# Spreading the Pool-engine product tiles across the TensorE schedule of layers 1, 2 and 0

A Trainium2 kernel in raw Bass, reviewed for correctness before it was run.

## The reference

~~~python
import numpy as np
import jax
import jax.numpy as jnp
def _softmax(x, axis=-1):
    return jax.nn.softmax(x, axis=axis)
def _gelu(x):
    return jax.nn.gelu(x, approximate=True)
def _silu(x):
    return jax.nn.silu(x)
def _sigmoid(x):
    return jax.nn.sigmoid(x)
def _layernorm(x, axis=-1, eps=1e-05):
    m = jnp.mean(x, axis=axis, keepdims=True)
    v = jnp.var(x, axis=axis, keepdims=True)
    return (x - m) / jnp.sqrt(v + eps)
def _scatter_add(tgt, idx, src, axis=0):
    return tgt.at[idx].add(src)
def _segment_sum(src, seg, n):
    return jax.ops.segment_sum(src, seg, n)
kernel_name = 'mk_dlrm_tower_d1_rec_r8_290ecc'
def setup_inputs(seed: int=0):
    np.random.seed(seed)
    _w = jnp.asarray
    def _rec_inputs():
        import jax
        import jax.numpy as jnp
        _tk = jax.random.key(seed)
        dense_ctx = jax.random.normal(jax.random.fold_in(_tk, 190), (2048, 16), jnp.float32)
        ids = jnp.stack([jax.random.randint(jax.random.fold_in(_tk, 200 + f), (2048,), 0, v, jnp.int32) for f, v in enumerate([125000, 12500, 1000, 1250, 12500, 1000, 1250, 12500, 1250, 12500, 1250, 1250, 1250, 125000, 1250, 12500, 12500, 125000, 12500, 1250, 1000, 12500, 1000, 125000, 12500, 125000, 12500, 1250, 12500, 1000, 125000, 125000])], axis=1)
        tbl_0 = 0.05 * jax.random.normal(jax.random.fold_in(_tk, 500 + 0), (125000, 16), jnp.float32)
        tbl_1 = 0.05 * jax.random.normal(jax.random.fold_in(_tk, 500 + 1), (12500, 16), jnp.float32)
        tbl_2 = 0.05 * jax.random.normal(jax.random.fold_in(_tk, 500 + 2), (1000, 16), jnp.float32)
        tbl_3 = 0.05 * jax.random.normal(jax.random.fold_in(_tk, 500 + 3), (1250, 16), jnp.float32)
        tbl_4 = 0.05 * jax.random.normal(jax.random.fold_in(_tk, 500 + 4), (12500, 16), jnp.float32)
        tbl_5 = 0.05 * jax.random.normal(jax.random.fold_in(_tk, 500 + 5), (1000, 16), jnp.float32)
        tbl_6 = 0.05 * jax.random.normal(jax.random.fold_in(_tk, 500 + 6), (1250, 16), jnp.float32)
        tbl_7 = 0.05 * jax.random.normal(jax.random.fold_in(_tk, 500 + 7), (12500, 16), jnp.float32)
        tbl_8 = 0.05 * jax.random.normal(jax.random.fold_in(_tk, 500 + 8), (1250, 16), jnp.float32)
        tbl_9 = 0.05 * jax.random.normal(jax.random.fold_in(_tk, 500 + 9), (12500, 16), jnp.float32)
        tbl_10 = 0.05 * jax.random.normal(jax.random.fold_in(_tk, 500 + 10), (1250, 16), jnp.float32)
        tbl_11 = 0.05 * jax.random.normal(jax.random.fold_in(_tk, 500 + 11), (1250, 16), jnp.float32)
        tbl_12 = 0.05 * jax.random.normal(jax.random.fold_in(_tk, 500 + 12), (1250, 16), jnp.float32)
        tbl_13 = 0.05 * jax.random.normal(jax.random.fold_in(_tk, 500 + 13), (125000, 16), jnp.float32)
        tbl_14 = 0.05 * jax.random.normal(jax.random.fold_in(_tk, 500 + 14), (1250, 16), jnp.float32)
        tbl_15 = 0.05 * jax.random.normal(jax.random.fold_in(_tk, 500 + 15), (12500, 16), jnp.float32)
        tbl_16 = 0.05 * jax.random.normal(jax.random.fold_in(_tk, 500 + 16), (12500, 16), jnp.float32)
        tbl_17 = 0.05 * jax.random.normal(jax.random.fold_in(_tk, 500 + 17), (125000, 16), jnp.float32)
        tbl_18 = 0.05 * jax.random.normal(jax.random.fold_in(_tk, 500 + 18), (12500, 16), jnp.float32)
        tbl_19 = 0.05 * jax.random.normal(jax.random.fold_in(_tk, 500 + 19), (1250, 16), jnp.float32)
        tbl_20 = 0.05 * jax.random.normal(jax.random.fold_in(_tk, 500 + 20), (1000, 16), jnp.float32)
        tbl_21 = 0.05 * jax.random.normal(jax.random.fold_in(_tk, 500 + 21), (12500, 16), jnp.float32)
        tbl_22 = 0.05 * jax.random.normal(jax.random.fold_in(_tk, 500 + 22), (1000, 16), jnp.float32)
        tbl_23 = 0.05 * jax.random.normal(jax.random.fold_in(_tk, 500 + 23), (125000, 16), jnp.float32)
        tbl_24 = 0.05 * jax.random.normal(jax.random.fold_in(_tk, 500 + 24), (12500, 16), jnp.float32)
        tbl_25 = 0.05 * jax.random.normal(jax.random.fold_in(_tk, 500 + 25), (125000, 16), jnp.float32)
        tbl_26 = 0.05 * jax.random.normal(jax.random.fold_in(_tk, 500 + 26), (12500, 16), jnp.float32)
        tbl_27 = 0.05 * jax.random.normal(jax.random.fold_in(_tk, 500 + 27), (1250, 16), jnp.float32)
        tbl_28 = 0.05 * jax.random.normal(jax.random.fold_in(_tk, 500 + 28), (12500, 16), jnp.float32)
        tbl_29 = 0.05 * jax.random.normal(jax.random.fold_in(_tk, 500 + 29), (1000, 16), jnp.float32)
        tbl_30 = 0.05 * jax.random.normal(jax.random.fold_in(_tk, 500 + 30), (125000, 16), jnp.float32)
        tbl_31 = 0.05 * jax.random.normal(jax.random.fold_in(_tk, 500 + 31), (125000, 16), jnp.float32)
        _rk = jax.random.fold_in(_tk, 7)
        W_top1 = 0.0693375 * jax.random.normal(jax.random.fold_in(_tk, 801), (208, 512), jnp.float32)
        W_top2 = 0.0441942 * jax.random.normal(jax.random.fold_in(_tk, 802), (512, 256), jnp.float32)
        W_top3 = 0.0625 * jax.random.normal(jax.random.fold_in(_tk, 803), (256, 1), jnp.float32)
        b_top1 = jnp.zeros((512,), jnp.float32)
        b_top2 = jnp.zeros((256,), jnp.float32)
        return (dense_ctx, ids, tbl_0, tbl_1, tbl_2, tbl_3, tbl_4, tbl_5, tbl_6, tbl_7, tbl_8, tbl_9, tbl_10, tbl_11, tbl_12, tbl_13, tbl_14, tbl_15, tbl_16, tbl_17, tbl_18, tbl_19, tbl_20, tbl_21, tbl_22, tbl_23, tbl_24, tbl_25, tbl_26, tbl_27, tbl_28, tbl_29, tbl_30, tbl_31, W_top1, b_top1, W_top2, b_top2, W_top3)
    dense_ctx, ids, tbl_0, tbl_1, tbl_2, tbl_3, tbl_4, tbl_5, tbl_6, tbl_7, tbl_8, tbl_9, tbl_10, tbl_11, tbl_12, tbl_13, tbl_14, tbl_15, tbl_16, tbl_17, tbl_18, tbl_19, tbl_20, tbl_21, tbl_22, tbl_23, tbl_24, tbl_25, tbl_26, tbl_27, tbl_28, tbl_29, tbl_30, tbl_31, W_top1, b_top1, W_top2, b_top2, W_top3 = _rec_inputs()
    def _L0_rec_setup():
        import jax, jax.numpy as jnp
        import numpy as np
        B, M, D = (2048, 32, 16)
        LAYERS = [64, 64, 64]
        key = jax.random.key(seed)
        ks = jax.random.split(key, 4)
        inp = {'embeddings': jax.random.normal(ks[0], (B, M, D), dtype=jnp.float32)}
        hk_1 = M
        for i, hk in enumerate(LAYERS):
            scale = (2.0 / (M * hk_1 + hk)) ** 0.5
            inp[f'W{i}'] = jax.random.normal(ks[i + 1], (M, hk_1, hk), dtype=jnp.float32) * scale
            hk_1 = hk
        return inp
    _L0_rec_all = _L0_rec_setup()
    _L0_rec_in = {k: v for k, v in _L0_rec_all.items() if k in ('W0', 'W1', 'W2')}
    del _L0_rec_all
    return {'dense_ctx': dense_ctx, 'ids': ids, 'tbl_0': tbl_0, 'tbl_1': tbl_1, 'tbl_2': tbl_2, 'tbl_3': tbl_3, 'tbl_4': tbl_4, 'tbl_5': tbl_5, 'tbl_6': tbl_6, 'tbl_7': tbl_7, 'tbl_8': tbl_8, 'tbl_9': tbl_9, 'tbl_10': tbl_10, 'tbl_11': tbl_11, 'tbl_12': tbl_12, 'tbl_13': tbl_13, 'tbl_14': tbl_14, 'tbl_15': tbl_15, 'tbl_16': tbl_16, 'tbl_17': tbl_17, 'tbl_18': tbl_18, 'tbl_19': tbl_19, 'tbl_20': tbl_20, 'tbl_21': tbl_21, 'tbl_22': tbl_22, 'tbl_23': tbl_23, 'tbl_24': tbl_24, 'tbl_25': tbl_25, 'tbl_26': tbl_26, 'tbl_27': tbl_27, 'tbl_28': tbl_28, 'tbl_29': tbl_29, 'tbl_30': tbl_30, 'tbl_31': tbl_31, 'W_top1': W_top1, 'b_top1': b_top1, 'W_top2': W_top2, 'b_top2': b_top2, 'W_top3': W_top3, 'L0_rec_W0': _L0_rec_in['W0'], 'L0_rec_W1': _L0_rec_in['W1'], 'L0_rec_W2': _L0_rec_in['W2']}
def reference(dense_ctx, ids, tbl_0, tbl_1, tbl_2, tbl_3, tbl_4, tbl_5, tbl_6, tbl_7, tbl_8, tbl_9, tbl_10, tbl_11, tbl_12, tbl_13, tbl_14, tbl_15, tbl_16, tbl_17, tbl_18, tbl_19, tbl_20, tbl_21, tbl_22, tbl_23, tbl_24, tbl_25, tbl_26, tbl_27, tbl_28, tbl_29, tbl_30, tbl_31, W_top1, b_top1, W_top2, b_top2, W_top3, L0_rec_W0, L0_rec_W1, L0_rec_W2):
    import jax
    import jax.numpy as jnp
    def _L0_rec_ref(embeddings, W0, W1, W2):
        import jax, jax.numpy as jnp
        import numpy as np
        B, M, D = (2048, 32, 16)
        LAYERS = [64, 64, 64]
        x0 = embeddings
        xk = x0
        outs = []
        for W in (W0, W1, W2):
            xk = jax.nn.relu(jnp.einsum('bmd,bhd,mhk->bkd', x0, xk, W))
            outs.append(jnp.sum(xk, axis=2))
        return jnp.concatenate(outs, axis=1)
    e = jnp.stack([tbl_0[ids[:, 0]], tbl_1[ids[:, 1]], tbl_2[ids[:, 2]], tbl_3[ids[:, 3]], tbl_4[ids[:, 4]], tbl_5[ids[:, 5]], tbl_6[ids[:, 6]], tbl_7[ids[:, 7]], tbl_8[ids[:, 8]], tbl_9[ids[:, 9]], tbl_10[ids[:, 10]], tbl_11[ids[:, 11]], tbl_12[ids[:, 12]], tbl_13[ids[:, 13]], tbl_14[ids[:, 14]], tbl_15[ids[:, 15]], tbl_16[ids[:, 16]], tbl_17[ids[:, 17]], tbl_18[ids[:, 18]], tbl_19[ids[:, 19]], tbl_20[ids[:, 20]], tbl_21[ids[:, 21]], tbl_22[ids[:, 22]], tbl_23[ids[:, 23]], tbl_24[ids[:, 24]], tbl_25[ids[:, 25]], tbl_26[ids[:, 26]], tbl_27[ids[:, 27]], tbl_28[ids[:, 28]], tbl_29[ids[:, 29]], tbl_30[ids[:, 30]], tbl_31[ids[:, 31]]], axis=1)
    z = _L0_rec_ref(e, L0_rec_W0, L0_rec_W1, L0_rec_W2)
    z = z.reshape(z.shape[0], -1)
    h = jnp.concatenate([z, dense_ctx], axis=1)
    h = jnp.maximum(h @ W_top1 + b_top1, 0.0)
    h = jnp.maximum(h @ W_top2 + b_top2, 0.0)
    y = h @ W_top3
    return y
_drawn_inputs = setup_inputs
def setup_inputs(seed=0):
    import zlib
    import numpy as np
    out = dict(_drawn_inputs(seed))
    spreads = {'b_top1': (0.0, 2.0), 'b_top2': (0.0, 0.8)}
    factors = {'tbl_0': 8.0,
     'tbl_1': 8.0,
     'tbl_2': 8.0,
     'tbl_3': 8.0,
     'tbl_4': 8.0,
     'tbl_5': 8.0,
     'tbl_6': 8.0,
     'tbl_7': 8.0,
     'tbl_8': 8.0,
     'tbl_9': 8.0,
     'tbl_10': 8.0,
     'tbl_11': 8.0,
     'tbl_12': 8.0,
     'tbl_13': 8.0,
     'tbl_14': 8.0,
     'tbl_15': 8.0,
     'tbl_16': 8.0,
     'tbl_17': 8.0,
     'tbl_18': 8.0,
     'tbl_19': 8.0,
     'tbl_20': 8.0,
     'tbl_21': 8.0,
     'tbl_22': 8.0,
     'tbl_23': 8.0,
     'tbl_24': 8.0,
     'tbl_25': 8.0,
     'tbl_26': 8.0,
     'tbl_27': 8.0,
     'tbl_28': 8.0,
     'tbl_29': 8.0,
     'tbl_30': 8.0,
     'tbl_31': 8.0,
     'L0_rec_W0': 3.481,
     'L0_rec_W1': 8.0,
     'L0_rec_W2': 8.0,
     'dense_ctx': 7.345}
    for name, (base, spread) in spreads.items():
        noise = np.random.default_rng([zlib.crc32(name.encode()), seed]).standard_normal(out[name].shape)
        drawn = base * np.exp(spread * noise) if base else spread * noise
        out[name] = jnp.asarray(drawn.astype(out[name].dtype))
    for name, factor in factors.items():
        out[name] = (out[name] * factor).astype(out[name].dtype)
    return out
~~~

## The kernel before

This version passed the check below.

~~~python
import concourse.bass as bass
from concourse import mybir
from contextlib import ExitStack
F32 = mybir.dt.float32
I32 = mybir.dt.int32
ALU = mybir.AluOpType
ACT = mybir.ActivationFunctionType
AX = mybir.AxisListType
P = 128
B, M, D, H = 2048, 32, 16, 64
NLAYER = 3
TILES = B // P
STEPS = 2 * TILES
CH = 512
DC = CH // P
COLS = 2 * CH
MT = M // 2
POOL_MT = {1: 3, 2: 4}
NSHIFT = M // 2
L0_MT = NSHIFT * M // P
GROUP = 4
SLOT_MT = 2
NSLOT = 4
L0_SLOTS = L0_MT // SLOT_MT
SLOT_WIDTHS = {1: (1, 2, 2, 2, 2, 2, 2), 2: (1, 2, 2, 2, 2, 2, 1)}
L12_SLOTS = len(SLOT_WIDTHS[1])
STEP_SLOTS = 2 * L12_SLOTS + L0_SLOTS
TURNS = range(1, TILES // 2 - 2)
FIRST_GATHERS = 28
TR_SLOTS = (2, 4)
SUM_SLOTS = (3, 4, 5)
POOL_SLOT = 2
GROUP_DMAS = GROUP * 2
F1, F2 = 512, 256
ZD = NLAYER * H
EARLY = TILES - CH // P
def following(i, p):
    return (i, 1) if p == 0 else (i + 1, 0)
def is_int(x, *values):
    return isinstance(x, int) and x in values
def slot_of(i, p, layer, k=0):
    s = 2 * i + p
    if layer == 0:
        return k if is_int(s, 0) else L0_SLOTS + (s - 1) * STEP_SLOTS + L12_SLOTS + k
    if layer == 1:
        return L0_SLOTS + s * STEP_SLOTS + k
    between = 0 if is_int(s, STEPS - 1) else L0_SLOTS
    return L0_SLOTS + s * STEP_SLOTS + L12_SLOTS + between + k
def slot_tiles(layer, k):
    return POOL_MT[layer] + sum(SLOT_WIDTHS[layer][:k]), SLOT_WIDTHS[layer][k]
def run_of(i, p, layer):
    s = 2 * i + p
    if layer == 0:
        return 0 if is_int(s, 0) else 3 * s - 1
    if layer == 1:
        return 1 if is_int(s, 0) else 3 * s
    return 3 * s + 2 if is_int(s, STEPS - 1) else 3 * s + 4
def before(i, p):
    return (i, 0) if p == 1 else (i - 1, 1)
def exists(i):
    return not isinstance(i, int) or i < TILES
def gathered_count(i, q):
    return 16 * M // 2 * (i - q + 2)
def all_turns(engine, tile):
    for i in range(2 * TURNS.start):
        tile(i, i % 2)
    with engine.Fori(TURNS.start, TURNS.stop) as j:
        for q in range(2):
            tile(2 * j + q, q)
    for i in range(2 * TURNS.stop, TILES):
        tile(i, i % 2)
def some_tile(i):
    return i if isinstance(i, int) else 1
def slot_buffer(i, p, layer, k):
    return slot_of(some_tile(i), p, layer, k) % NSLOT
def run_parity(i, p, layer):
    return run_of(some_tile(i), p, layer) % 2
def pool_run(i, p, layer):
    return 2 * (2 * i + p) + layer - 1
def cin(nc, dense_t, ids, tables, w_top1, b_top1, w_top2, b_top2, w_top3, w0_pair, w0_swap, w0_diag,
        w1, w2, z_dram, out):
    ctx = ExitStack()
    with ctx:
        def sb(name, shape, dt=F32):
            return ctx.enter_context(nc.sbuf_tensor(name, shape, dt))
        def sem(name):
            return ctx.enter_context(nc.semaphore(name))
        ident = sb("ident", [P, P])
        ids_sb = [sb(f"ids_sb{q}", [P, M], I32) for q in range(2)]
        emb = [sb(f"emb{q}", [P, M, D]) for q in range(2)]
        x0t = [sb(f"x0t{p}", [P, COLS]) for p in range(2)]
        squares = sb("squares", [2 * M, COLS])
        shifted = sb("shifted", [P, L0_MT, COLS])
        rep0 = [sb(f"rep0_{p}", [P, GROUP, COLS]) for p in range(2)]
        rep123 = sb("rep123", [P, MT - GROUP, COLS])
        slots = [sb(f"slot{n}", [P, 2, SLOT_MT, CH]) for n in range(NSLOT)]
        pool_prod = {layer: sb(f"pool_prod{layer}", [P, 2, n, CH]) for layer, n in POOL_MT.items()}
        x_pool = [sb(f"x_pool{p}", [P, 2, CH]) for p in range(2)]
        stacked = [sb(f"stacked{p}", [P, CH]) for p in range(2)]
        zhalf = sb("zhalf", [P, NLAYER, P])
        zfull = [sb(f"zfull{q}", [P, NLAYER, P]) for q in range(2)]
        zother = sb("zother", [P, NLAYER, P])
        z_tile = sb("z_tile", [P, 2, P])
        z_last = sb("z_last", [P, 2, CH])
        w0_sb = sb("w0_sb", [P, L0_MT, H])
        wd_sb = sb("wd_sb", [2 * M, H])
        w12_sb = [sb(f"w{n}_sb", [P, MT, H]) for n in (1, 2)]
        b1_sb = sb("b1_sb", [P, F1 // P])
        b2_sb = sb("b2_sb", [P, F2 // P])
        w0_swap_sb = pool_prod[1][:, 0, 0, 0:L0_MT * H].rearrange("p (j k) -> p j k", j=L0_MT)
        sh = shifted[:, :, :].rearrange("p a b -> p (a b)")
        wt1 = [sh[:, F1 * n:F1 * (n + 1)] for n in range(2)]
        wt2 = sh[:, 4 * F1:4 * F1 + 4 * F2].rearrange("p (t n) -> p t n", t=F1 // P)
        wt3 = sh[:, 4 * F1 + 4 * F2:4 * F1 + 4 * F2 + F2 // P]
        h1 = rep123[:, 0:8, :].rearrange("p a b -> p (a b)").rearrange("p (t n) -> p t n", t=F1 // P)
        z_early = rep0[0][:, 0:3, :].rearrange("p a b -> p (a b)").rearrange("p (l n) -> p l n", l=2)
        h2 = rep123[:, 8:12, :].rearrange("p a b -> p (a b)").rearrange("p (t n) -> p t n", t=F2 // P)
        y_sb = rep0[1][:, 0, 0:CH]
        acc = [ctx.enter_context(nc.psum_tensor(f"acc{n}", [P, CH], F32)) for n in range(NLAYER)]
        x_ps = [ctx.enter_context(nc.psum_tensor(f"x_ps{n}", [P, 2, CH], F32)) for n in range(2)]
        tr = ctx.enter_context(nc.psum_tensor("tr", [P, CH], F32))
        weights_in = sem("weights_in")
        w0_summed = sem("w0_summed")
        ident_made = sem("ident_made")
        ids_in = sem("ids_in")
        gathered = [sem(f"gathered{q}") for q in range(2)]
        transposed = sem("transposed")
        x0_halfway = sem("x0_halfway")
        x0_ready = sem("x0_ready")
        shifted_in = [sem(f"shifted_in{k}") for k in range(L0_SLOTS)]
        rep0_in = [sem(f"rep0_in{p}") for p in range(2)]
        rep_in = [None] + [sem(f"rep{g}_in") for g in (1, 2, 3)]
        slot_full = sem("slot_full")
        slot_used = sem("slot_used")
        pool_full = sem("pool_full")
        pool_used = [None] + [sem(f"pool_used{n}") for n in (1, 2)]
        acc_used = sem("acc_used")
        x_ready = sem("x_ready")
        x_pool_ready = sem("x_pool_ready")
        summed = sem("summed")
        z_summed = sem("z_summed")
        z_moved = sem("z_moved")
        z_ready = sem("z_ready")
        z_stored = sem("z_stored")
        mlp_in = sem("mlp_in")
        mlp_full = sem("mlp_full")
        mlp_out = sem("mlp_out")
        y_stored = sem("y_stored")
        mlp_banks = [tr[:, :], acc[0][:, :], acc[1][:, :], acc[2][:, :]]
        block = ctx.enter_context(nc.Block())
        def rep_tiles(p, t0, n):
            if t0 < GROUP:
                return rep0[p][:, t0:t0 + n, :]
            return rep123[:, t0 - GROUP:t0 - GROUP + n, :]
        @block.sync
        def _(sp):
            def load_ids(i, q):
                sp.dma_start(ids_sb[q][:, :], ids[bass.ts(i, P), :]).then_inc(ids_in, 16)
            def load_shifted(p, k, odds=(0, 1)):
                for j in range(SLOT_MT * k, SLOT_MT * (k + 1)):
                    for g in range(P // M):
                        if g % 2 not in odds:
                            continue
                        q = P // M * j + g + 1 + (P // 2 if g % 2 else 0)
                        sp.dma_start(shifted[M * g:M * g + M, j, :], x0t[p][q:q + M, :])\
                            .then_inc(shifted_in[k], 16)
            def load_group(p, g, signal):
                for m in range(2 * GROUP * g, 2 * GROUP * (g + 1)):
                    lo = H * (m % 2)
                    src = x0t[p][lo + m % M:lo + m % M + 1, :]
                    sp.dma_start(rep_tiles(p, m // 2, 1)[lo:lo + H, 0, :],
                                 src.unsqueeze(1).broadcast_to([1, H, COLS])).then_inc(signal, 16)
            def load_groups123(i, p, before):
                for g in (1, 2, 3):
                    sp.wait_ge(slot_full, slot_of(*before, 2, 2 * g) + 1)
                    load_group(p, g, rep_in[g])
            load_ids(0, 0)
            load_ids(1, 1)
            sp.dma_start(w0_sb[:, :, :], w0_pair).then_inc(weights_in, 16)
            sp.dma_start(w0_swap_sb, w0_swap).then_inc(weights_in, 16)
            for p in range(2):
                sp.dma_start(wd_sb[M * p:M * p + M, :], w0_diag).then_inc(weights_in, 16)
            for n, w in enumerate((w1, w2)):
                sp.dma_start(w12_sb[n][:, :, :], w.rearrange("(t a) h k -> (a h) t k", a=2))\
                    .then_inc(weights_in, 16)
            sp.dma_start(b1_sb[:, :], b_top1.rearrange("(t p) -> p t", p=P),
                         allow_slow_non_contiguous=True).then_inc(weights_in, 16)
            sp.dma_start(b2_sb[:, :], b_top2.rearrange("(t p) -> p t", p=P),
                         allow_slow_non_contiguous=True).then_inc(weights_in, 16)
            sp.dma_start(z_last[H:H + D, 1, :], dense_t[:, P * EARLY:]).then_inc(mlp_in, 16)
            sp.wait_ge(gathered[0], gathered_count(0, 0))
            load_ids(2, 0)
            sp.wait_ge(x0_halfway, 1)
            load_shifted(0, 0, odds=[0])
            sp.wait_ge(x0_ready, 2)
            load_shifted(0, 0, odds=[1])
            load_shifted(0, 1)
            load_group(0, 0, rep0_in[0])
            for g in (1, 2, 3):
                load_group(0, g, rep_in[g])
            sp.wait_ge(x0_ready, 4)
            for k in range(L0_SLOTS):
                sp.wait_ge(slot_full, slot_of(0, 0, 0, k) + 1)
                load_shifted(1, k)
            load_group(1, 0, rep0_in[1])
            def store_z(i):
                sp.wait_ge(z_ready, i + 1)
                sp.dma_start(z_dram[0, :, bass.ts(i, P)], z_tile[:, 0, :]).then_inc(z_stored, 16)
                sp.dma_start(z_dram[1, 0:H, bass.ts(i, P)], z_tile[0:H, 1, :]).then_inc(z_stored, 16)
            def tile(i, q):
                for p in range(2):
                    after = following(i, p)
                    if p == 1 and exists(i + 3):
                        sp.wait_ge(gathered[1 - q], gathered_count(i + 1, 1 - q))
                        load_ids(i + 3, 1 - q)
                    if exists(i + 1):
                        sp.wait_ge(slot_full, slot_of(i, p, 2, 0) + 1)
                        load_shifted(p, 0)
                    if exists(after[0]):
                        load_groups123(*after, (i, p))
                    if exists(i + 1):
                        load_shifted(p, 1)
                    if exists(i + 1):
                        sp.wait_ge(pool_full, pool_run(i, p, 2) + 1)
                        load_group(p, 0, rep0_in[p])
                if not is_int(i, 0, *range(EARLY + 1, TILES)):
                    store_z(i - 1)
            all_turns(sp, tile)
            sp.wait_ge(pool_full, pool_run(TILES - 1, 0, 2) + 1)
            sp.wait_ge(z_stored, 32 * EARLY)
            sp.dma_start(z_early[:, 0, :], z_dram[0, :, 0:P * EARLY]).then_inc(mlp_in, 16)
            sp.dma_start(z_early[0:H, 1, :], z_dram[1, 0:H, 0:P * EARLY]).then_inc(mlp_in, 16)
            sp.dma_start(z_early[H:H + D, 1, :], dense_t[:, 0:P * EARLY]).then_inc(mlp_in, 16)
            sp.dma_start(wt1[0], w_top1[0:2 * H, :]).then_inc(mlp_in, 16)
            sp.dma_start(wt1[1][0:H + D, :], w_top1[2 * H:, :]).then_inc(mlp_in, 16)
            sp.dma_start(wt2, w_top2.rearrange("(t p) n -> p t n", p=P)).then_inc(mlp_in, 16)
            sp.dma_start(wt3, w_top3.rearrange("(t p) o -> p (t o)", p=P),
                         allow_slow_non_contiguous=True).then_inc(mlp_in, 16)
            sp.wait_ge(mlp_out, (B // CH) * (F1 // P + F2 // P) + 1)
            sp.dma_start(out.rearrange("(n c) o -> n (c o)", c=CH), y_sb[0:P:P // (B // CH), :])\
                .then_inc(y_stored, 16)
            sp.wait_ge(y_stored, 16)
        @block.gpsimd
        def _(pool):
            def gather(q, ms):
                for m in ms:
                    nc.gpsimd.indirect_dma_start(
                        emb[q][:, m, :], None, tables[m][:, :],
                        bass.IndirectOffsetOnAxis(ap=ids_sb[q][:, m:m + 1], axis=0),
                    ).then_inc(gathered[q], 16)
            nc.gpsimd.memset(ident[:, :], 0.0).then_inc(ident_made, 1)
            pool.wait_ge(ident_made, 1)
            nc.gpsimd.affine_select(out=ident[:, :], in_=ident[:, :], compare_op=ALU.not_equal, fill=1.0,
                                    base=0, pattern=[[-1, P]], channel_multiplier=1).then_inc(ident_made, 1)
            pool.wait_ge(ids_in, 32)
            gather(0, range(M))
            gather(1, range(FIRST_GATHERS))
            pool.wait_ge(w0_summed, 1)
            def products(i, p, layer):
                run = pool_run(i, p, layer)
                if layer == 1:
                    pool.wait_ge(rep0_in[p], (i + 1) * 16 * GROUP_DMAS)
                pool.wait_ge(x_pool_ready, run + 1)
                if not is_int(2 * i + p, 0):
                    pool.wait_ge(pool_used[layer], 2 * i + p)
                nc.gpsimd.tensor_tensor(
                    pool_prod[layer][:, :, :, :],
                    x_pool[p][:, :, :].unsqueeze(2).broadcast_to([P, 2, POOL_MT[layer], CH]),
                    rep_tiles(p, 0, POOL_MT[layer]).rearrange("p t (c n) -> p c t n", c=2),
                    ALU.mult).then_inc(pool_full, 1)
            def await_next(i):
                pool.wait_ge(ids_in, 16 * (i + 3))
                pool.wait_ge(transposed, 2 * (2 * i + 2))
            def tile(i, q):
                for p in range(2):
                    if p == 0 and exists(i + 2) and not is_int(i, 0):
                        await_next(i)
                    products(i, p, 1)
                    middle = M // 2
                    if is_int(i, 0):
                        middle = M // 2 - (M - FIRST_GATHERS)
                        if p == 0:
                            gather(1, range(FIRST_GATHERS, M))
                            await_next(0)
                    if exists(i + 2):
                        gather(q, range(middle, M) if p else range(middle))
                    products(i, p, 2)
            all_turns(pool, tile)
        @block.vector
        def _(dve):
            def product(i, p, layer, k, x, x0):
                n = slot_of(i, p, layer, k)
                if not is_int(n, *range(NSLOT)):
                    dve.wait_ge(slot_used, n - NSLOT + 1)
                width = x0.shape[1]
                chunks = slice(0, 2)
                if layer == 2 and k == 0:
                    taken = 2 * (2 * (2 * i + p) + layer - 1)
                    dve.wait_ge(x_ready, taken + 1)
                    nc.vector.tensor_tensor(slots[slot_buffer(i, p, layer, k)][:, 0, 0:width, :],
                                            x[:, 0, :].unsqueeze(1).broadcast_to([P, width, CH]),
                                            x0[:, :, 0:CH], ALU.mult)
                    dve.wait_ge(x_ready, taken + 2)
                    chunks = slice(1, 2)
                nc.vector.tensor_tensor(slots[slot_buffer(i, p, layer, k)][:, chunks, 0:width, :],
                                        x[:, chunks, :].unsqueeze(2).broadcast_to(
                                            [P, chunks.stop - chunks.start, width, CH]),
                                        x0.rearrange("p t (c n) -> p c t n", c=2)[:, chunks],
                                        ALU.mult).then_inc(slot_full, 1)
            def layer0(i, p):
                s = 2 * i + p
                dve.wait_ge(x0_ready, 2 * (s + 1))
                for k in range(L0_SLOTS):
                    dve.wait_ge(shifted_in[k], 16 * NSHIFT // L0_SLOTS * (s + 1))
                    product(i, p, 0, k, x0t[p][:, :].rearrange("p (c n) -> p c n", c=2),
                            shifted[:, SLOT_MT * k:SLOT_MT * (k + 1), :])
            def layer12(i, p, layer, ks):
                for k in ks:
                    t, width = slot_tiles(layer, k)
                    if layer == 1:
                        if k == 0:
                            dve.wait_ge(rep0_in[p], (i + 1) * 16 * GROUP_DMAS)
                            dve.wait_ge(x_ready, 4 * (2 * i + p) + 2)
                        for g in (1, 2, 3):
                            if GROUP * g in range(t, t + width):
                                dve.wait_ge(rep_in[g], (2 * i + p + 1) * 16 * GROUP_DMAS)
                    product(i, p, layer, k, x_ps[p][:, :, :], rep_tiles(p, t, width))
            def sum_over_d(i, q, p, layer):
                run = run_of(i, p, layer)
                z = zfull[q] if p else zhalf
                if p == 1 and layer == 0 and not is_int(i, 0, 1):
                    dve.wait_ge(z_ready, i - 1)
                dve.wait_ge(acc_used, run + 1)
                nc.vector.tensor_reduce(z[:, layer, :],
                                        stacked[run_parity(i, p, layer)][:, :].rearrange("p (d b) -> p b d", d=DC),
                                        AX.X, ALU.add).then_inc(summed, 1)
                if p == 1:
                    dve.wait_ge(summed, run + 1)
                    total = nc.vector.tensor_tensor(z[:, layer, :], zhalf[:, layer, :], z[:, layer, :], ALU.add)
                    if layer == 2:
                        total.then_inc(z_summed, 1)
            def add_chunks(i, q):
                dve.wait_ge(z_moved, i + 1)
                if is_int(i, *range(EARLY, TILES)):
                    z, cols = z_last, bass.ts(i - EARLY, P)
                else:
                    z, cols = z_tile, slice(0, P)
                    if not is_int(i, 0):
                        dve.wait_ge(z_stored, 32 * i)
                nc.vector.tensor_tensor(z[0:H, :, cols], zfull[q][0:H, 0:NLAYER:2, :], zother[0:H, 0:NLAYER:2, :],
                                        ALU.add)
                last = nc.vector.tensor_tensor(z[H:P, 0, cols], zfull[q][H:P, 1, :], zother[H:P, 1, :], ALU.add)
                last.then_inc(z_ready, 1)
            dve.wait_ge(weights_in, 16 * 8)
            nc.vector.tensor_tensor(w0_sb[:, 0:L0_MT - 1, :], w0_sb[:, 0:L0_MT - 1, :],
                                    w0_swap_sb[:, 0:L0_MT - 1, :], ALU.add)
            nc.vector.tensor_tensor(w0_sb[0:P - M, L0_MT - 1, :], w0_sb[0:P - M, L0_MT - 1, :],
                                    w0_swap_sb[0:P - M, L0_MT - 1, :], ALU.add).then_inc(w0_summed, 1)
            layer0(0, 0)
            def tile(i, q):
                for p in range(2):
                    after = following(i, p)
                    layer12(i, p, 1, range(L12_SLOTS))
                    if exists(after[0]):
                        layer0(*after)
                    if is_int(2 * i + p, 0):
                        sum_over_d(0, 0, 0, 0)
                    layer12(i, p, 2, range(SUM_SLOTS[0]))
                    if p == 1 and not is_int(i, 0):
                        add_chunks(i - 1, 1 - q)
                    sum_over_d(i, q, p, 1)
                    layer12(i, p, 2, range(SUM_SLOTS[0], SUM_SLOTS[1]))
                    if not is_int(2 * i + p, 0):
                        earlier = before(i, p)
                        sum_over_d(earlier[0], q if p else 1 - q, earlier[1], 2)
                    layer12(i, p, 2, range(SUM_SLOTS[1], SUM_SLOTS[2]))
                    if exists(after[0]):
                        sum_over_d(after[0], 1 - q if p else q, after[1], 0)
                    layer12(i, p, 2, range(SUM_SLOTS[2], L12_SLOTS))
            all_turns(dve, tile)
            sum_over_d(TILES - 1, 1, 1, 2)
            add_chunks(TILES - 1, 1)
        @block.tensor
        def _(pe):
            def transpose(i, q, p, c):
                s = 2 * i + p
                if p == 0 and c == 0:
                    pe.wait_ge(gathered[q], gathered_count(i, q))
                if c == 1 or not is_int(s, 0):
                    pe.wait_ge(x0_ready, 2 * s + c)
                for d in range(DC):
                    last = nc.tensor.transpose(tr[0:M, P * d:P * (d + 1)], emb[q][:, :, (2 * p + c) * DC + d],
                                               ident[:, :])
                last.then_inc(transposed, 1)
            def pair_tile(bank, weight, moving, start, stop):
                for c in range(2):
                    last = nc.tensor.matmul(bank[H * c:H * c + H, :], weight, moving[:, c, :],
                                            start=start, stop=stop)
                return last
            def take_bank(i, p, layer):
                if not is_int(2 * i + p, 0):
                    pe.wait_ge(acc_used, run_of(*before(i, p), layer) + 1)
                return acc[layer]
            def from_slots(i, p, layer, bank, weights, ks):
                for k in ks:
                    pe.wait_ge(slot_full, slot_of(i, p, layer, k) + 1)
                    first, width = slot_tiles(layer, k) if layer else (SLOT_MT * k, SLOT_MT)
                    for j in range(width):
                        last = pair_tile(bank, weights[:, first + j, :],
                                         slots[slot_buffer(i, p, layer, k)][:, :, j, :],
                                         start=layer > 0 and (k, j) == (0, 0),
                                         stop=layer < 2 and first + j == weights.shape[1] - 1)
                    last.then_inc(slot_used, 1)
            def layer0(i, p):
                bank = take_bank(i, p, 0)
                pe.wait_ge(x0_ready, 2 * (2 * i + p + 1))
                pair_tile(bank, wd_sb[M * p:M * p + M, :],
                          squares[M * p:M * p + M, :].rearrange("p (c n) -> p c n", c=2), True, False)
                from_slots(i, p, 0, bank, w0_sb, range(L0_SLOTS))
            def from_pool(i, p, layer, stop):
                pe.wait_ge(pool_full, pool_run(i, p, layer) + 1)
                for t in range(POOL_MT[layer]):
                    last = pair_tile(acc[layer], w12_sb[layer - 1][:, t, :], pool_prod[layer][:, :, t, :], False,
                                     stop and t == POOL_MT[layer] - 1)
                last.then_inc(pool_used[layer], 1)
            def layer1(i, p, next_step):
                bank = take_bank(i, p, 1)
                for k in range(L12_SLOTS):
                    if next_step and k in TR_SLOTS:
                        transpose(*next_step, TR_SLOTS.index(k))
                    if k == POOL_SLOT:
                        from_pool(i, p, 1, stop=False)
                    from_slots(i, p, 1, bank, w12_sb[0], [k])
            def layer2(i, p):
                from_slots(i, p, 2, take_bank(i, p, 2), w12_sb[1], range(L12_SLOTS))
            pe.wait_ge(weights_in, 16 * 8)
            pe.wait_ge(ident_made, 2)
            pe.wait_ge(w0_summed, 1)
            for p in range(2):
                for c in range(2):
                    transpose(0, 0, p, c)
            layer0(0, 0)
            def mlp1(n, t, u):
                cols = slice(CH * n, CH * (n + 1))
                z = z_early[:, :, cols] if n < EARLY * P // CH else z_last
                if u >= 4:
                    pe.wait_ge(mlp_out, u - 3)
                nc.tensor.matmul(mlp_banks[u % 4], wt1[0][:, P * t:P * (t + 1)], z[:, 0, :],
                                 start=True, stop=False)
                nc.tensor.matmul(mlp_banks[u % 4], wt1[1][0:H + D, P * t:P * (t + 1)], z[0:H + D, 1, :],
                                 start=False, stop=True).then_inc(mlp_full, 1)
            def tile(i, q):
                for p in range(2):
                    after = following(i, p)
                    next_but_one = (i + 1, 1 - q, p) if exists(i + 1) else None
                    layer1(i, p, next_but_one)
                    if not is_int(2 * i + p, 0):
                        from_pool(*before(i, p), 2, stop=True)
                    if is_int(2 * i + p, STEPS - 1):
                        pe.wait_ge(mlp_in, 16 * 8)
                        pe.wait_ge(acc_used, run_of(i, p, 0) + 1)
                        for t in range(2):
                            mlp1(0, t, t)
                    if exists(after[0]):
                        layer0(*after)
                    layer2(i, p)
            all_turns(pe, tile)
            from_pool(TILES - 1, 1, 2, stop=True)
            pe.wait_ge(acc_used, NLAYER * STEPS)
            for n in range(B // CH):
                if n == EARLY * P // CH:
                    pe.wait_ge(z_ready, TILES)
                for t in range(2 if n == 0 else 0, F1 // P):
                    mlp1(n, t, F1 // P * n + t)
            u = B // CH * (F1 // P)
            for n in range(B // CH):
                cols = slice(CH * n, CH * (n + 1))
                for t in range(F2 // P):
                    pe.wait_ge(mlp_out, max(u - 3, (n + 1) * (F1 // P)))
                    for q in range(F1 // P):
                        last = nc.tensor.matmul(mlp_banks[u % 4], wt2[:, q, P * t:P * (t + 1)], h1[:, q, cols],
                                                start=(q == 0), stop=(q == F1 // P - 1))
                    last.then_inc(mlp_full, 1)
                    u += 1
            pe.wait_ge(mlp_out, u)
            for q in range(F2 // P):
                for n in range(B // CH):
                    last = nc.tensor.matmul(mlp_banks[0][32 * n:32 * n + 1, :], wt3[:, q:q + 1],
                                            h2[:, q, CH * n:CH * (n + 1)], start=(q == 0), stop=(q == F2 // P - 1))
            last.then_inc(mlp_full, 1)
        @block.scalar
        def _(act):
            def take_x0(i, p):
                s = 2 * i + p
                if not is_int(i, 0):
                    act.wait_ge(rep0_in[p], i * 16 * GROUP_DMAS)
                    for g in (1, 2, 3):
                        act.wait_ge(rep_in[g], (s - 1) * 16 * GROUP_DMAS)
                for c in range(2):
                    cols = slice(CH * c, CH * (c + 1))
                    act.wait_ge(transposed, 2 * s + c + 1)
                    for g in range(P // M):
                        copy = nc.scalar.activation(x0t[p][M * g:M * g + M, cols], tr[0:M, :], ACT.Copy)
                        if (c, g) == (1, 1) and is_int(s, 0):
                            copy.then_inc(x0_halfway, 1)
                    nc.scalar.activation(squares[M * p:M * p + M, cols], tr[0:M, :], ACT.Square)\
                        .then_inc(x0_ready, 1)
            def finish(i, p, layer):
                run = run_of(i, p, layer)
                bank = acc[layer]
                if layer == 2:
                    act.wait_ge(pool_used[2], 2 * i + p + 1)
                else:
                    act.wait_ge(slot_used, slot_of(i, p, layer) + (L12_SLOTS if layer else L0_SLOTS))
                def both_halves(x, c):
                    for half in range(2):
                        last = nc.scalar.activation(x[H * half:H * half + H, c, :],
                                                    bank[H * c:H * c + H, :], ACT.Relu)
                    return last
                if layer < 2:
                    for c in range(2):
                        both_halves(x_ps[p], c).then_inc(x_ready, 1)
                    if layer == 1:
                        act.wait_ge(pool_full, pool_run(i, p, 1) + 1)
                    elif not is_int(i, 0):
                        act.wait_ge(pool_full, pool_run(i - 1, p, 2) + 1)
                    both_halves(x_pool[p], 0)
                    both_halves(x_pool[p], 1).then_inc(x_pool_ready, 1)
                if not is_int(run, 0, 1):
                    act.wait_ge(summed, run - 1)
                nc.scalar.activation(stacked[run_parity(i, p, layer)][:, :], bank[:, :], ACT.Relu)\
                    .then_inc(acc_used, 1)
            take_x0(0, 0)
            take_x0(0, 1)
            finish(0, 0, 0)
            def swap_chunks(i, q):
                act.wait_ge(z_summed, i + 1)
                nc.scalar.activation(zother[0:H, 0:NLAYER:2, :], zfull[q][H:P, 0:NLAYER:2, :], ACT.Copy)
                nc.scalar.activation(zother[H:P, 1, :], zfull[q][0:H, 1, :], ACT.Copy).then_inc(z_moved, 1)
            def tile(i, q):
                for p in range(2):
                    after = following(i, p)
                    if p == 1 and not is_int(i, 0):
                        swap_chunks(i - 1, 1 - q)
                    if exists(i + 1):
                        take_x0(i + 1, p)
                    finish(i, p, 1)
                    if not is_int(2 * i + p, 0):
                        finish(*before(i, p), 2)
                    if exists(after[0]):
                        finish(*after, 0)
            all_turns(act, tile)
            finish(TILES - 1, 1, 2)
            swap_chunks(TILES - 1, 1)
            act.wait_ge(weights_in, 16 * 8)
            act.wait_ge(slot_full, slot_of(TILES - 1, 1, 2) + L12_SLOTS)
            act.wait_ge(pool_full, pool_run(TILES - 1, 1, 2) + 1)
            u = 0
            for bias, hidden, width in ((b1_sb, h1, F1), (b2_sb, h2, F2)):
                for n in range(B // CH):
                    for t in range(width // P):
                        act.wait_ge(mlp_full, u + 1)
                        nc.scalar.activation(hidden[:, t, CH * n:CH * (n + 1)], mlp_banks[u % 4], ACT.Relu,
                                             bias=bias[:, t:t + 1]).then_inc(mlp_out, 1)
                        u += 1
            act.wait_ge(mlp_full, u + 1)
            for n in range(B // CH):
                last = nc.scalar.activation(y_sb[32 * n:32 * n + 1, :], mlp_banks[0][32 * n:32 * n + 1, :], ACT.Copy)
            last.then_inc(mlp_out, 1)
def kernel(**inputs):
    import numpy as np
    import concourse.bacc as bacc
    from concourse import mybir as mb
    from concourse.bass_utils import run_bass_kernel_spmd
    w0 = np.asarray(inputs["L0_rec_W0"])
    m = np.arange(M)[None, :, None]
    shift = (np.arange(P // M)[:, None, None] + 1) + P // M * np.arange(L0_MT)[None, None, :]
    h = (m + shift) % M
    m = np.broadcast_to(m, h.shape)
    named = {
        "dense_t": np.ascontiguousarray(np.asarray(inputs["dense_ctx"]).T),
        "ids": np.ascontiguousarray(inputs["ids"]),
        **{f"tbl_{n}": np.ascontiguousarray(inputs[f"tbl_{n}"]) for n in range(M)},
        **{k: np.ascontiguousarray(inputs[k]) for k in ("W_top1", "b_top1", "W_top2", "b_top2", "W_top3")},
        "w0_pair": np.ascontiguousarray(w0[m, h].reshape(P, L0_MT, H)),
        "w0_swap": np.ascontiguousarray(w0[h, m].reshape(P, L0_MT, H)),
        "w0_diag": np.ascontiguousarray(w0[np.arange(M), np.arange(M)]),
        "W1": np.ascontiguousarray(inputs["L0_rec_W1"]),
        "W2": np.ascontiguousarray(inputs["L0_rec_W2"]),
    }
    nc = bacc.Bacc("TRN2", target_bir_lowering=False, num_devices=1)
    args = {k: nc.dram_tensor(f"in_{k}", a.shape, mb.dt.from_np(a.dtype), kind="ExternalInput").ap()
            for k, a in named.items()}
    z_dram = nc.dram_tensor("z_dram", (2, P, P * EARLY), mb.dt.float32, kind="Internal").ap()
    out = nc.dram_tensor("out_y", (B, 1), mb.dt.float32, kind="ExternalOutput").ap()
    cin(nc, args["dense_t"], args["ids"], [args[f"tbl_{n}"] for n in range(M)], args["W_top1"],
        args["b_top1"], args["W_top2"], args["b_top2"], args["W_top3"], args["w0_pair"], args["w0_swap"],
        args["w0_diag"], args["W1"], args["W2"], z_dram, out)
    r = run_bass_kernel_spmd(nc, [{f"in_{k}": a for k, a in named.items()}], core_ids=[0])
    return r.results[0]["out_y"]
~~~

## The change

The change breaks the consumption of the GpSimd-made products into single tiles, so that TensorE interleaves them with the slots filled by VectorE instead of taking them in one run. Layer 1 takes its three Pool tiles before slots 1, 2 and 3. Layer 2 takes two tiles before its own slots 5 and 6, a third after the next step's layer 1, and the fourth between the two slots of the following layer 0. One wait on `pool_full` precedes the first tile of each product, and one increment of `pool_used` follows the last.

~~~diff
--- before.py
+++ after.py
@@ -28,9 +28,10 @@
 TURNS = range(1, TILES // 2 - 2)
 FIRST_GATHERS = 28
 TR_SLOTS = (2, 4)
 SUM_SLOTS = (3, 4, 5)
-POOL_SLOT = 2
+POOL_SLOTS = {1: {1: (0,), 2: (1,), 3: (2,)}, 2: {5: (0,), 6: (1,)}}
+LATE_POOL = {"after layer 1": (2,), "in layer 0": (3,)}
 GROUP_DMAS = GROUP * 2
 F1, F2 = 512, 256
 ZD = NLAYER * H
 EARLY = TILES - CH // P
@@ -410,30 +411,33 @@
                                          slots[slot_buffer(i, p, layer, k)][:, :, j, :],
                                          start=layer > 0 and (k, j) == (0, 0),
                                          stop=layer < 2 and first + j == weights.shape[1] - 1)
                     last.then_inc(slot_used, 1)
-            def layer0(i, p):
+            def layer0(i, p, between=None):
                 bank = take_bank(i, p, 0)
                 pe.wait_ge(x0_ready, 2 * (2 * i + p + 1))
                 pair_tile(bank, wd_sb[M * p:M * p + M, :],
                           squares[M * p:M * p + M, :].rearrange("p (c n) -> p c n", c=2), True, False)
-                from_slots(i, p, 0, bank, w0_sb, range(L0_SLOTS))
-            def from_pool(i, p, layer, stop):
-                pe.wait_ge(pool_full, pool_run(i, p, layer) + 1)
-                for t in range(POOL_MT[layer]):
+                for k in range(L0_SLOTS):
+                    from_slots(i, p, 0, bank, w0_sb, [k])
+                    if k == 0 and between:
+                        between()
+            def from_pool(i, p, layer, tiles):
+                if 0 in tiles:
+                    pe.wait_ge(pool_full, pool_run(i, p, layer) + 1)
+                for t in tiles:
+                    final = t == POOL_MT[layer] - 1
                     last = pair_tile(acc[layer], w12_sb[layer - 1][:, t, :], pool_prod[layer][:, :, t, :], False,
-                                     stop and t == POOL_MT[layer] - 1)
-                last.then_inc(pool_used[layer], 1)
-            def layer1(i, p, next_step):
-                bank = take_bank(i, p, 1)
+                                     final and layer == 2)
+                    if final:
+                        last.then_inc(pool_used[layer], 1)
+            def layer12(i, p, layer, next_step=None):
+                bank = take_bank(i, p, layer)
                 for k in range(L12_SLOTS):
                     if next_step and k in TR_SLOTS:
                         transpose(*next_step, TR_SLOTS.index(k))
-                    if k == POOL_SLOT:
-                        from_pool(i, p, 1, stop=False)
-                    from_slots(i, p, 1, bank, w12_sb[0], [k])
-            def layer2(i, p):
-                from_slots(i, p, 2, take_bank(i, p, 2), w12_sb[1], range(L12_SLOTS))
+                    from_pool(i, p, layer, POOL_SLOTS[layer].get(k, ()))
+                    from_slots(i, p, layer, bank, w12_sb[layer - 1], [k])
             pe.wait_ge(weights_in, 16 * 8)
             pe.wait_ge(ident_made, 2)
             pe.wait_ge(w0_summed, 1)
             for p in range(2):
@@ -452,21 +456,25 @@
             def tile(i, q):
                 for p in range(2):
                     after = following(i, p)
                     next_but_one = (i + 1, 1 - q, p) if exists(i + 1) else None
-                    layer1(i, p, next_but_one)
+                    layer12(i, p, 1, next_but_one)
                     if not is_int(2 * i + p, 0):
-                        from_pool(*before(i, p), 2, stop=True)
+                        from_pool(*before(i, p), 2, LATE_POOL["after layer 1"])
                     if is_int(2 * i + p, STEPS - 1):
                         pe.wait_ge(mlp_in, 16 * 8)
                         pe.wait_ge(acc_used, run_of(i, p, 0) + 1)
                         for t in range(2):
                             mlp1(0, t, t)
+                    late = () if is_int(2 * i + p, 0) else LATE_POOL["in layer 0"]
                     if exists(after[0]):
-                        layer0(*after)
-                    layer2(i, p)
+                        layer0(*after, between=lambda: from_pool(*before(i, p), 2, late))
+                    else:
+                        from_pool(*before(i, p), 2, late)
+                    layer12(i, p, 2)
             all_turns(pe, tile)
-            from_pool(TILES - 1, 1, 2, stop=True)
+            for tiles in LATE_POOL.values():
+                from_pool(TILES - 1, 1, 2, tiles)
             pe.wait_ge(acc_used, NLAYER * STEPS)
             for n in range(B // CH):
                 if n == EARLY * P // CH:
                     pe.wait_ge(z_ready, TILES)
~~~

## The check

The check is the build for the chip, then a run in the instruction-level simulator with its race detector on. The run must end, and the outputs must be finite and agree with the reference within bounds. The ways it can end:

A. it passes
B. a data race: two accesses to the same memory (SBUF, PSUM or DRAM) that nothing orders, a PSUM bank conflict among them
C. a semaphore race: a wait that different increments can meet, or an increment or clear that is not ordered with a wait and can change what the wait sees
D. deadlock or hang: instructions wait on each other for ever, whether the build finds the cycle, the simulator stops, or the run times out
E. NaN or inf turns up in an output or on the way
F. wrong values: finite, but they differ from the reference by more than the check allows
G. a read of memory that was never written or still holds another tile's data, or an access out of bounds
H. the build refuses the kernel: no space, an operand or instruction that the hardware rules do not allow, or a check of the builder such as low-precision accumulation
I. the chip stops the program with an error

## The review, before the run

Only TensorE's program changes. The questions are whether each Pool tile is taken once, inside its accumulation group, and whether the moved wait and increment close a cycle. Steps are written t = 2i+p.

**Coverage.** `POOL_SLOTS[1]` gives tiles 0, 1, 2, matching `POOL_MT[1]` = 3. Layer 2 takes 0 and 1 in `POOL_SLOTS[2]`, then 2 and 3 from `LATE_POOL`, matching 4. Slot indices run 0..6, so keys 5 and 6 are reached. After the last step the loop over `LATE_POOL.values()` takes tiles 2 and 3 of step 31. Step 31 has no following layer 0, and its `else` branch takes tile 3 of step 30.

**Step 0.** The first late call is guarded, and the second has `late = ()`. An empty tuple neither waits nor issues, so the negative tile from `before(0, 0)` is never used. The lambda is called at once, so it sees the current `i`, `p` and `late`.

**Accumulation flags.** In both layers `start` is on slot 0, tile 0, ahead of every Pool tile. Layer 1 stops in slot 6, after its last Pool tile at slot 3. Layer 2 stops on tile 3, the last matmul into `acc[2]`. The layer 0 group opened in between is in `acc[0]`, another bank. The zero region of its starting matmul, as named in the Trainium skill's PSUM page, therefore never reaches the open group.

**Bank reads.** ScalarE reads `acc[1]` after all seven layer 1 slots are used, which covers the Pool tiles by TensorE program order. It reads `acc[2]` after `act.wait_ge(pool_used[2], 2 * i + p + 1)`, and that increment now sits on tile 3. The next layer 2 takes the bank after `acc_used >= run_of(before) + 1`.

**`pool_prod` reuse.** `pool_full` is awaited only when tile 0 is in the call, and later tiles follow in program order. Pool overwrites the buffer only after `pool_used[layer] >= t`, raised once per step by the final tile. Counts are unchanged.

**Cycle through the later `pool_used[2]`.** This place deserves the least trust. Product (t,2) on Pool needs `pool_used[2] >= t`, which TensorE raises inside `layer0(t+1)`, after slot 0 and before `layer2(t)`.
- That slot needs VectorE's first layer 0 product, written before any layer 2 slot of t. With `NSLOT` = 4 it reuses layer 1 slot 3, already consumed.
- Its bank needs `finish(t,0)`, and x0 needs `take_x0(t+1)`. Both precede ScalarE's wait in `finish(t-1,2)`.
- VectorE waits for `finish(t-1,2)` only after four layer 2 slots. By then it has long written both layer 0 slots.

**Cycle through the earlier `pool_full`.** At slot 5 of `layer2(t)` TensorE waits for product (t,2). That product needs `x_pool_ready` from `finish(t,1)`, which needs layer 1 complete and product (t,1), both past. Pool's `await_next` needs transposes from the preceding step. Slot 1 of layer 1 waits for product (t,1), whose inputs are `finish(t,0)` and a `rep0` load issued in sync step t-2. Neither depends on later layer 1 work. In step 0 Pool issues the last four gathers of tile 1 after that product, which needs nothing from layer 1, so the transpose at slot 2 still gets its rows.

**Last step.** `mlp_in` is awaited before tile 3 of step 30. The sync engine needs only `pool_full` of (30,2) and `z_stored` for tiles 0–11, both earlier. `mlp1` writes `tr` and `acc[0]` after `acc_used >= 93`, past their last readers. `finish(30,2)` gives `acc_used` = 95, which `take_bank` for the last layer 2 wants.

**Loop body.** With symbolic `i`, `is_int` is false and the general path is used. Slot parity is unchanged, since 32 slots per tile is a multiple of 4.

**Numerics.** Only the fp32 summation order moves. Shapes and memory are untouched.

A 93%, B 2%, C 1%, D 2%, E 0.3%, F 1%, G 0.2%, H 0.4%, I 0.1%

Forecast: A

## The result

The version passed the check.

## Why

The build, the simulator run and the race detector accepted the new order. The orderings below are read from the code. None was tested by leaving its line out, so every slip named here is not run. Steps are written t = 2i+p.

**Each tile is taken once.** `POOL_SLOTS` and `LATE_POOL` give layer 1 tiles 0–2 and layer 2 tiles 0–3, which matches `POOL_MT`. Tiles 2 and 3 of step t are consumed during step t+1, and those of step 31 after the last trip. Step 0 has no predecessor: the first late call is guarded, and the second gets `late = ()`, for which `from_pool` neither waits nor issues.

**Accumulation groups.** No Pool tile is keyed to slot 0, so the matmul with `start=layer > 0 and (k, j) == (0, 0)` always precedes them. A Pool tile issued before it would have lost its sum, because a starting matmul overwrites. The layer 2 group stays open across the next step's layer 1 and the first slot of the following layer 0, but those write `acc[1]`, `acc[0]` and, through the transposes, `tr`. On the last step `mlp1` writes `tr` and `acc[0]`. The Trainium skill's PSUM page limits a starting matmul's clear to its own bank and quadrants.

**Readers of the banks.** ScalarE reads `acc[1]` after all seven layer 1 slots are used, with no wait on `pool_used[1]`. This is enough because the Pool tiles sit before slots 1, 2 and 3, ahead of slot 6 in TensorE's program. A tile after slot 6 would have been read too early or raced. `acc[2]` is read after `act.wait_ge(pool_used[2], 2 * i + p + 1)`, and `if final:` puts that increment on tile 3. An increment per call would have released the bank and Pool's buffer early. The next layer 2 takes the bank through `take_bank`.

**The cycle that could have closed.** In TensorE's order, step t runs layer 1 of t, tile 2 of t-1, slot 0 of `layer0(t+1)`, tile 3 of t-1, slot 1 of `layer0(t+1)`, then `layer12(i, p, 2)`.
- Product (t,2) on Pool waits for `pool_used[2]` to reach t, which tile 3 of t-1 raises.
- TensorE first waits for product (t,2) before slot 5 of layer 2, which is later in its program. The increment therefore comes before the wait.
- Moving tile 3 past that wait would also have put it behind `take_bank` of the same layer 2, which needs `finish(t-1,2)` and so that increment: TensorE and ScalarE would have been left waiting on each other.

Slot 0 of `layer0(t+1)` can itself arrive. VectorE writes it before any layer 2 slot of t. Its number is 9+16t, so it needs slot 5+16t free, and that is layer 1's slot 3. Its bank needs `finish(t,0)`, which ScalarE runs before `finish(t-1,2)`. VectorE waits for the latter only after four layer 2 slots.

**The earlier wait in layer 1.** The wait for product (t,1) now stands before slot 1, ahead of the transpose at slot 2. That product needs `finish(t,0)`, a `rep0` load issued in sync step t-2 (before the loop for steps 0 and 1) and, after step 0, `pool_used[1]` at t. All of these come earlier. In step 0 Pool issues the last four gathers of tile 1 after the product, and the product does not need them.

**Last step.** Tile 3 of step 30 raises `pool_used[2]` to 31. `finish(30,2)` then brings `acc_used` to 95, the value `take_bank` wants for the last layer 2. The `mlp_in` wait before that tile depends on product (30,2), which TensorE has already consumed in part.

The result does not show whether the schedule is faster, nor how far the new fp32 summation order moved the outputs.

## On a chip

The pass does not show a chip run. That a group left open in `acc[2]` survives starting matmuls in other banks rests on the zero-region measurements of the Trainium skill's PSUM page; whether the interleaving saves time on a chip rests on nothing shown.

## The review in hindsight

The forecast was right. The deciding step was to follow the `pool_used[2]` increment to its new place, "inside `layer0(t+1)`, after slot 0 and before `layer2(t)`", which puts it ahead of the new wait at slot 5. The review then asked what that layer 0 slot itself needs from VectorE and ScalarE, including the slot that `NSLOT` = 4 makes it reuse. That closed the path through ScalarE's later `finish(t-1,2)`.

It also saw that ScalarE's read of `acc[1]` rests on TensorE program order. It handled the two ends of the run separately: the empty `late` of step 0 and the `else` branch of step 31. No real flaw shows against the result.

## What to carry to other kernels

When one block of consumption is split into pieces, check that the wait stands before the first piece, the increment is on the last piece only, and the pieces together cover every index once. Then place the moved increment and every wait that depends on it in the consumer's program order, since an increment moved behind such a wait closes a cycle. For PSUM accumulation, keep every piece after the starting matmul and no later than the event the reader waits for, and check that no other starting matmul or transpose issued in between shares the bank and quadrant. Work out the first and last trips separately.
